# A change to a kernel

A Trainium2 kernel in Tile for eight cores. Each change is traced through the code before it is run; then its result is given, and at the end why.

## The inputs

From the reference program:

~~~python
kernel_name = 'mk_perceiver_d1_seqx_r2_32679e'
~~~

The reference program's inputs, by name, type and shape, before any split over the cores:

~~~text
x: bfloat16 [8, 128, 512]
ctx_1024: bfloat16 [8, 2048, 512]
L0_xattn_wq: bfloat16 [512, 512]
L0_xattn_bq: bfloat16 [512]
L0_xattn_wk: bfloat16 [512, 512]
L0_xattn_bk: bfloat16 [512]
L0_xattn_wv: bfloat16 [512, 512]
L0_xattn_bv: bfloat16 [512]
L0_xattn_wo: bfloat16 [512, 512]
L0_xattn_bo: bfloat16 [512]
L0_attn_Wq: bfloat16 [1024, 512]
L0_attn_Wk: bfloat16 [1024, 512]
L0_attn_Wv: bfloat16 [1024, 512]
L0_attn_Wo: bfloat16 [512, 1024]
L0_attn_lq1: bfloat16 [16, 32]
L0_attn_lk1: bfloat16 [16, 32]
L0_attn_lq2: bfloat16 [16, 32]
L0_attn_lk2: bfloat16 [16, 32]
L0_attn_rms_scale: bfloat16 [64]
L0_ffn_gate_w: bfloat16 [512, 8]
L0_ffn_gate_b: bfloat16 [8]
L0_ffn_expert_w: bfloat16 [8, 512, 512]
L0_ffn_expert_b: bfloat16 [8, 512]
~~~

## The kernel

This version passes the check below.

~~~python
from concourse import mybir
import concourse.bass as bass
from concourse.masks import make_identity
FP = mybir.dt.float32
BF = mybir.dt.bfloat16
AF = mybir.ActivationFunctionType
ALU = mybir.AluOpType
AX = mybir.AxisListType
ET = mybir.EngineType
CORES = ("core_a", "core_b", "hbm")
def input_shard_spec():
    return {"x": (CORES, None, None), "ctx_1024": (CORES, None, None)}
def kernel(tc, ins, outs):
    nc = tc.nc
    with tc.tile_pool(name="sb", bufs=1) as sb, tc.tile_pool(name="rot", bufs=2) as rot, \
            tc.tile_pool(name="ps", bufs=1, space=bass.MemoryType.PSUM) as ps:
        with tc.manual_schedule(engines={ET.PE, ET.DVE, ET.Activation, ET.Pool}):
            fin = compute(tc, nc, ins, sb, rot, ps)
        every = sb.tile([128, 2, 8, 256], BF, name="every", tag="PT2")
        with tc.collective(replica_groups=[list(range(8))], shared_outs=[every[:]], sems=2) as cc:
            for i in range(2):
                cc.remote_dma_broadcast_einops(every[:, i], fin[i][:], remote_sem=cc.sems[i], repeat="R p f -> S p R f")
            for i in range(2):
                cc.wait_inc(cc.sems[i], 16, acquire=[every[:, i]])
                nc.sync.dma_start(out=outs[0][:, :, i * 256:(i + 1) * 256].rearrange("r p f -> p r f"), in_=every[:, i])
def compute(tc, nc, ins, sb, rot, ps):
    x_d = ins["x"][0]
    ctx_d = ins["ctx_1024"][0]
    D, NCH = 512, 4
    SC = 32.0 ** -0.5
    V_, A_, G_, mm = nc.vector, nc.scalar, nc.gpsimd, nc.tensor.matmul
    def wtile(shape=(128, 512), dt=FP):
        return ps.tile(list(shape), dt, name="w", tag="w", bufs=2)
    def stile(shape=(128, 512), dt=FP):
        return ps.tile(list(shape), dt, name="s", tag="s", bufs=5)
    def otile(shape=(128, 512), dt=FP):
        return ps.tile(list(shape), dt, name="o", tag="o", bufs=1)
    def hslice(i):
        return slice(i * 256, (i + 1) * 256)
    def load_T(name, src, pieces=1):
        rows, cols = src.shape
        t = sb.tile([128, cols // 128, rows], BF, name=name, tag=name)
        r = rows // pieces
        for i in range(pieces):
            nc.sync.dma_start_transpose(out=t[:, :, i * r:(i + 1) * r], in_=src[i * r:(i + 1) * r, :])
        return t
    zz = sb.tile([128, 512], BF, name="zz")
    V_.memset(zz[:], 0.0)
    x_sb = sb.tile([128, D], BF, name="x_sb")
    A_.dma_start(out=x_sb[:], in_=x_d)
    A_.preload_act_table_set("natural_log_exp_and_others")
    bqk = sb.tile([128, 2, 4], BF, name="bqk")
    wk_d = ins["L0_xattn_wk"]
    wkT = sb.tile([128, 4, 512], BF, name="wkT")
    nc.sync.dma_start_transpose(out=wkT[:, :, 0:256], in_=wk_d[0:256, :])
    cT = [load_T("cT0", ctx_d[0:512, :])]
    with nc.allow_non_contiguous_dma(reason="small bias"):
        nc.sync.dma_start(out=bqk[:, 1], in_=ins["L0_xattn_bk"].rearrange("(m p) -> p m", p=128))
        nc.sync.dma_start_transpose(out=wkT[:, :, 256:512], in_=wk_d[256:512, :])
        wvT = load_T("wvT", ins["L0_xattn_wv"][:, :])
        wqT = load_T("wqT", ins["L0_xattn_wq"][:, :])
        nc.sync.dma_start(out=bqk[:, 0], in_=ins["L0_xattn_bq"].rearrange("(m p) -> p m", p=128))
    for c in range(1, NCH):
        cT.append(load_T(f"cT{c}", ctx_d[c * 512:(c + 1) * 512, :]))
    woT = load_T("woT", ins["L0_xattn_wo"][:, :])
    aqT = load_T("aqT", ins["L0_attn_Wq"][:, :])
    akT = load_T("akT", ins["L0_attn_Wk"][:, :])
    avT = load_T("avT", ins["L0_attn_Wv"][:, :])
    aoT = load_T("aoT", ins["L0_attn_Wo"][:, :])
    ident = sb.tile([128, 128], BF, name="ident")
    make_identity(nc, ident[:])
    V = [sb.tile([128, 16, 33], BF, name=f"V{i}") for i in range(16)]
    for i in range(16):
        G_.memset(V[i][:, :, 32:33], 1.0)
    maskn = sb.tile([128, 4, 128], BF, name="maskn")
    G_.memset(maskn[:], 0.0)
    G_.affine_select(out=maskn[:], in_=maskn[:], pattern=[[0, 4], [1, 128]], compare_op=ALU.is_ge,
                     fill=-30000.0, base=0, channel_multiplier=-1)
    maskf = maskn[:].rearrange("p a b -> p (a b)")
    bo_r = sb.tile([1, D], BF, name="bo_r")
    G_.dma_start(out=bo_r[:], in_=ins["L0_xattn_bo"].rearrange("(o d) -> o d", o=1))
    bv_bc = sb.tile([128, D], BF, name="bv_bc")
    G_.dma_start(out=bv_bc[:], in_=ins["L0_xattn_bv"].rearrange("(o d) -> o d", o=1).broadcast_to([128, D]))
    lq = []
    for n in ("lq1", "lk1", "lq2", "lk2"):
        t = sb.tile([1, 16, 32], BF, name=n)
        G_.dma_start(out=t[:], in_=ins["L0_attn_" + n].rearrange("(o h) d -> o h d", o=1))
        lq.append(t)
    identn = sb.tile([128, 128], BF, name="identn")
    G_.tensor_scalar(identn[:], ident[:], -1.0, None, op0=ALU.mult)
    gb_r = sb.tile([1, 8], BF, name="gb_r")
    G_.dma_start(out=gb_r[:], in_=ins["L0_ffn_gate_b"].rearrange("(o d) -> o d", o=1))
    gw = sb.tile([128, 4, 8], BF, name="gw")
    G_.dma_start(out=gw[:], in_=ins["L0_ffn_gate_w"].rearrange("(k p) e -> p k e", p=128))
    eb = sb.tile([8, D], BF, name="eb")
    G_.dma_start(out=eb[:], in_=ins["L0_ffn_expert_b"][:, :])
    rs = sb.tile([128, 1], BF, name="rs")
    for i in range(2):
        G_.dma_start(out=rs[i * 64:(i + 1) * 64], in_=ins["L0_attn_rms_scale"].rearrange("(p o) -> p o", o=1))
    pr = []
    for a, b in ((0, 1), (2, 3)):
        t = rot.tile([1, 16, 32], FP, name="pr", tag="t2")
        G_.tensor_tensor(out=t[:], in0=lq[a][:], in1=lq[b][:], op=ALU.mult)
        pr.append(t)
    eps = sb.tile([128, 1], FP, name="eps")
    V_.memset(eps[:], 1e-5)
    ones1 = sb.tile([1, 128], FP, name="ones1")
    V_.memset(ones1[:], 1.0)
    ones1b = sb.tile([1, 128], BF, name="ones1b")
    V_.memset(ones1b[:], 1.0)
    onec = sb.tile([128, 1], BF, name="onec")
    V_.memset(onec[:], 1.0)
    def warm(s, n):
        for _ in range(n):
            mm(s[:], lhsT=zz[:, 0:128], rhs=zz[:], start=True, stop=False, skip_group_check=True)
    def fill_mask(s):
        mm(s[:], lhsT=ident[:], rhs=maskf, start=True, stop=False, skip_group_check=True)
    def ln_stats(parts, name):
        st = sb.tile([128, len(parts), 6], FP, name=name + "st")
        mv = sb.tile([128, 2], FP, name=name + "mv")
        rstd = sb.tile([128, 1], FP, name=name + "rs")
        for i, p in enumerate(parts):
            V_.bn_stats(out=st[:, i], in_=p)
        V_.bn_aggr(out=mv[:], in_=st[:])
        A_.activation(rstd[:], mv[:, 1:2], AF.Ln, bias=eps[:], scale=1.0)
        A_.activation(rstd[:], rstd[:], AF.Exp, scale=-0.5)
        return mv, rstd
    def ln_apply_T(parts, mv, rstd, name):
        h = sb.tile([128, 512], BF, name=name + "h", tag="lnh")
        hT = sb.tile([128, 4, 128], BF, name=name + "hT", tag="lnhT")
        xc = sb.tile([128, 256], FP, name=name + "xc", tag="lnxc")
        nmr = sb.tile([128, 1], FP, name=name + "nmr")
        V_.tensor_scalar(xc[:], parts[0], mv[:, 0:1], None, op0=ALU.subtract)
        V_.scalar_tensor_tensor(out=nmr[:], in0=mv[:, 0:1], scalar=-1.0, in1=rstd[:], op0=ALU.mult, op1=ALU.mult)
        V_.tensor_scalar(h[:, hslice(0)], xc[:], rstd[:], None, op0=ALU.mult)
        A_.activation(h[:, hslice(1)], parts[1], AF.Identity, bias=nmr[:], scale=rstd[:])
        for i in range(2):
            p = (otile, stile)[i]((128, 2, 128), BF)
            for k in range(2):
                kk = i * 2 + k
                nc.tensor.transpose(p[:, k], h[:, kk * 128:(kk + 1) * 128], ident[:])
            V_.tensor_copy(hT[:, 2 * i:2 * i + 2], p[:])
        return hT
    warm(stile(), 9)
    qT = sb.tile([128, 4, 128], BF, name="qT")
    KT = [[sb.tile([128, 512], BF, name=f"KT{c}_{m}") for m in range(4)] for c in range(NCH)]
    PTc = [sb.tile([128, 16, 4, 128], BF, name=f"PT{c}", tag=f"PT{c}") for c in range(NCH)]
    bqkf = sb.tile([128, 2, 4], FP, name="bqkf")
    def K_mm(g):
        c, m = divmod(g, 4)
        kp = stile() if g < 2 else wtile()
        for k in range(4):
            mm(kp[:], lhsT=wkT[:, k, m * 128:(m + 1) * 128], rhs=cT[c][:, k], start=(k == 0), stop=(k == 3))
        return kp
    def K_unit(g, kp=None):
        c, m = divmod(g, 4)
        kp = kp or K_mm(g)
        if g < 4:
            A_.activation(KT[c][m][:], kp[:], AF.Identity, bias=bqkf[:, 1, m:m + 1])
        else:
            V_.tensor_scalar(KT[c][m][:], kp[:], bqkf[:, 1, m:m + 1], None, op0=ALU.add)
    def V_unit(kt):
        c, t = divmod(kt, 4)
        vp = wtile()
        for k in range(4):
            mm(vp[:], lhsT=cT[c][:, k, t * 128:(t + 1) * 128], rhs=wvT[:, k], start=(k == 0), stop=(k == 3))
        V_.tensor_tensor(out=V[kt][:, :, 0:32], in0=vp[:].rearrange("p (h d) -> p h d", d=32),
                         in1=bv_bc[:].rearrange("p (h d) -> p h d", d=32), op=ALU.add)
    def S_batch(g):
        c, m = divmod(g, 4)
        s = [stile() for _ in range(4)]
        for t in range(4):
            for j in range(4):
                r = slice(32 * j, 32 * j + 32)
                mm(s[j][:, t * 128:(t + 1) * 128], lhsT=KT[c][m][r, t * 128:(t + 1) * 128],
                   rhs=qT[r, m], start=True, stop=True)
        for j in range(4):
            A_.activation(PTc[c][:, m * 4 + j], s[j][:].rearrange("p (a b) -> p a b", b=128), AF.Exp, scale=SC)
    O = [None, None]
    okf = sb.tile([128, 64], BF, name="okf")
    okv = sb.tile([128, 64], FP, name="okv")
    okc = sb.tile([128, 64], FP, name="okc")
    rl = okv[:, 0:16].unsqueeze(2)
    def clamp(a, b):
        G_.tensor_scalar(okc[:, a:b], okv[:, a:b], 2.0 ** -60, 2.0 ** 60, op0=ALU.max, op1=ALU.min)
    def PV_unit(kt, g=0, heads=range(8)):
        c, t = divmod(kt, 4)
        if O[g] is None:
            O[g] = (otile, stile)[g]()
        for hh in heads:
            h = g * 8 + hh
            mm(O[g][:, hh * 33:(hh + 1) * 33], lhsT=PTc[c][:, h, t], rhs=V[kt][:, h],
               start=(kt == 0 and hh == 0), stop=(kt == 15), skip_group_check=True)
    mv, rstd = ln_stats([x_sb[:]], "ln1")
    kp01 = [K_mm(0), K_mm(1)]
    h1T = ln_apply_T([x_sb[:, hslice(0)], x_sb[:, hslice(1)]], mv, rstd, "ln1")
    V_.tensor_copy(bqkf[:, 1], bqk[:, 1])
    K_unit(0, kp01[0])
    K_unit(1, kp01[1])
    K_unit(2)
    K_unit(3)
    V_unit(0)
    V_.tensor_copy(bqkf[:, 0], bqk[:, 0])
    qp = stile((128, 4, 128))
    for m in range(4):
        for k in range(4):
            mm(qp[:, m], lhsT=wqT[:, k, m * 128:(m + 1) * 128], rhs=h1T[:, k], start=(k == 0), stop=(k == 3))
    V_.tensor_tensor(out=qT[:], in0=qp[:], in1=bqkf[:, 0].unsqueeze(2).broadcast_to([128, 4, 128]), op=ALU.add)
    V_unit(1)
    plan = ["V2 V3", "K4 V4", "K5 V5", "K6 V6", "K7 V7", "K8 V8", "K9 P0 P1 P2", "K10 V9", "K11 V10", "K12 V11",
            "K13 P3 P4 P5", "K14 V12", "K15 V13", "V14 P6 P7 P8", "V15 P9 P10 P11", ""]
    for g in range(16):
        S_batch(g)
        for u in plan[g].split():
            {"K": K_unit, "V": V_unit, "P": PV_unit}[u[0]](int(u[1:]))
        if g == 6:
            sm = [sb.tile([1, 16], FP, name=f"sm{i}") for i in range(2)]
            ex = [sb.tile([1, 16], FP, name=f"ex{i}") for i in range(2)]
            V_.reduce_sum(out=sm[0][:], in_=pr[0][:], axis=AX.X)
        if g == 7:
            V_.reduce_sum(out=sm[1][:], in_=pr[1][:], axis=AX.X)
        if g == 9:
            for i in range(2):
                A_.activation(ex[i][:], sm[i][:], AF.Exp)
        if g == 10:
            rsf = sb.tile([128, 1], FP, name="rsf")
            V_.tensor_scalar(rsf[:], rs[:], 1.0 - 0.8, None, op0=ALU.mult)
            lam1 = sb.tile([1, 2, 16], FP, name="lam1")
            V_.scalar_tensor_tensor(out=lam1[:, 0], in0=ex[0][:], scalar=0.8, in1=ex[1][:], op0=ALU.add, op1=ALU.subtract)
            V_.scalar_tensor_tensor(out=lam1[:, 1], in0=lam1[:, 0], scalar=-1.0, in1=lam1[:, 0], op0=ALU.mult, op1=ALU.max)
            V_.tensor_scalar(lam1[:, 1], lam1[:, 1], 1.0, None, op0=ALU.add)
            V_.reciprocal(lam1[:, 1], lam1[:, 1])
    ewt = [sb.tile([128, 4, 4, 512], BF, name=f"ew{i}", tag=f"PT{i}") for i in range(2)]
    ew = [ewt[e // 4][:, e % 4] for e in range(8)]
    for e in range(8):
        nc.sync.dma_start(out=ew[e], in_=ins["L0_ffn_expert_w"][e].rearrange("(k p) d -> p k d", p=128))
    co = sb.tile([128, 16, 32], BF, name="co")
    cof = co[:].rearrange("p h d -> p (h d)")
    coT = sb.tile([128, 4, 128], BF, name="coT")
    xw = [wtile((128, 256)) for _ in range(2)]
    def resid(i):
        mm(xw[i][:], lhsT=ident[:], rhs=x_sb[:, hslice(i)], start=True, stop=False, skip_group_check=True)
        mm(xw[i][:], lhsT=ones1b[:], rhs=bo_r[:, hslice(i)], start=False, stop=False, skip_group_check=True)
    def norm(g):
        og = O[g][:, 0:264].rearrange("p (h d) -> p h d", d=33)
        hs = slice(g * 8, g * 8 + 8)
        V_.reciprocal(rl[:, hs], og[:, :, 32:33])
        V_.tensor_tensor(out=co[:, hs], in0=og[:, :, 0:32], in1=rl[:, hs].broadcast_to([128, 8, 32]), op=ALU.mult)
    def tr(g):
        p = otile((128, 2, 128), BF)
        for k in range(2):
            kk = g * 2 + k
            nc.tensor.transpose(p[:, k], cof[:, kk * 128:(kk + 1) * 128], ident[:])
        V_.tensor_copy(coT[:, 2 * g:2 * g + 2], p[:])
    def wo(hg, i):
        mm(xw[i][:], lhsT=coT[:, hg], rhs=woT[:, hg, hslice(i)], start=False, stop=(hg == 3), skip_group_check=True)
    for kt in range(8):
        PV_unit(kt, 1)
    for kt in range(12, 16):
        PV_unit(kt, 0)
    norm(0)
    for kt in range(8, 12):
        PV_unit(kt, 1)
    for kt in range(12, 16):
        PV_unit(kt, 1, range(4))
    tr(0)
    for kt in range(12, 16):
        PV_unit(kt, 1, range(4, 8))
    norm(1)
    clamp(0, 16)
    resid(0)
    resid(1)
    lam2 = sb.tile([128, 2, 16], FP, name="lam2")
    lps = stile((128, 2, 16))
    mm(lps[:], lhsT=ones1[:], rhs=lam1[:], start=True, stop=True)
    A_.activation(lam2[:], lps[:], AF.Copy)
    lam, la = lam2[:, 0], lam2[:, 1]
    tr(1)
    S2 = [stile() for _ in range(4)]
    for i in range(2):
        wo(0, i)
        wo(1, i)
    for i in range(2):
        wo(2, i)
        wo(3, i)
    xwa = [p[:] for p in xw]
    mv, rstd = ln_stats(xwa, "ln2")
    for j in (0, 1, 2, 3, 0, 1, 2, 3):
        fill_mask(S2[j])
    h2T = ln_apply_T(xwa, mv, rstd, "ln2")
    x1h = sb.tile([128, D], BF, name="x1h")
    x1l = sb.tile([128, D], BF, name="x1l")
    for i in range(2):
        A_.activation(x1h[:, hslice(i)], xw[i][:], AF.Copy)
        V_.tensor_tensor(out=x1l[:, hslice(i)], in0=xw[i][:], in1=x1h[:, hslice(i)], op=ALU.subtract)
    aq = sb.tile([128, 8, 128], BF, name="aq")
    ak = sb.tile([128, 8, 128], BF, name="ak")
    V2 = sb.tile([128, 1024], BF, name="V2")
    P2 = sb.tile([128, 8, 4, 128], BF, name="P2", tag="PT3")
    def qk_unit(half, dst, w, pt, eng):
        p = pt((128, 4, 128))
        for kh in range(2):
            for mi in range(4):
                m = half * 4 + mi
                for k in range(2 * kh, 2 * kh + 2):
                    mm(p[:, mi], lhsT=w[:, k, m * 128:(m + 1) * 128], rhs=h2T[:, k],
                       start=(k == 0 and mi == 0), stop=(k == 3), skip_group_check=True)
        if eng is A_:
            A_.activation(dst[:, half * 4:half * 4 + 4], p[:], AF.Copy)
        else:
            V_.tensor_copy(dst[:, half * 4:half * 4 + 4], p[:])
    def v_unit(half, pt):
        p = pt()
        for k in range(4):
            mm(p[:], lhsT=h2T[:, k], rhs=avT[:, k, half * 512:(half + 1) * 512], start=(k == 0), stop=(k == 3))
        V_.tensor_tensor(out=V2[:, half * 512:(half + 1) * 512].rearrange("p (h d) -> p h d", d=64),
                         in0=p[:].rearrange("p (h d) -> p h d", d=64),
                         in1=la[:, half * 8:half * 8 + 8].unsqueeze(2).broadcast_to([128, 8, 64]), op=ALU.mult)
    def s2_unit(half, S):
        for mi in range(4):
            for j in range(4):
                r = slice(32 * j, 32 * j + 32)
                m = half * 4 + mi
                mm(S[j][:, mi * 128:(mi + 1) * 128], lhsT=ak[r, m], rhs=aq[r, m], start=False, stop=(mi == 3), skip_group_check=True)
        for j in (1, 3, 0, 2):
            A_.activation(P2[:, half * 4 + j], S[j][:].rearrange("p (a b) -> p a b", b=128), AF.Exp, scale=SC)
    oc = sb.tile([128, 16, 64], BF, name="oc")
    ocf = oc[:].rearrange("p h d -> p (h d)")
    ocT = sb.tile([128, 8, 128], BF, name="ocT")
    yw = None
    post = [None, None]
    def pv2(half):
        hs = slice(half * 8, half * 8 + 8)
        Lp = [wtile((128, 8)) for _ in range(2)]
        Oh = [(otile if half == 0 and i == 0 else stile)() for i in range(2)]
        r2 = sb.tile([128, 8], FP, name=f"r2{half}")
        l1s = sb.tile([128, 8], FP, name=f"l1s{half}")
        t2 = rot.tile([128, 512], BF, name="t2", tag="t2b")
        for comp in (1, 0):
            for j in (comp, comp + 2):
                for mi in range(4):
                    hl = 2 * mi + j // 2
                    mm(Lp[comp][:, hl:hl + 1], lhsT=P2[:, half * 4 + j, mi], rhs=onec[:],
                       start=(j < 2 and mi == 0), stop=True, skip_group_check=True)
            if comp == 1:
                ks = slice(16 + half * 16, 24 + half * 16)
                V_.reciprocal(okv[:, ks], Lp[1][:])
                V_.tensor_tensor(out=r2[:], in0=okv[:, ks], in1=lam[:, hs], op=ALU.mult)
            else:
                V_.tensor_tensor(out=r2[:], in0=r2[:], in1=Lp[0][:], op=ALU.mult)
                A_.activation(okv[:, half * 16 + 24:half * 16 + 32], Lp[0][:], AF.Copy)
                V_.tensor_tensor(out=l1s[:], in0=Lp[0][:], in1=la[:, hs], op=ALU.mult)
                G_.tensor_tensor(out=l1s[:], in0=l1s[:], in1=l1s[:], op=ALU.mult)
                clamp(16 + half * 16, 32 + half * 16)
            for j in (comp, comp + 2):
                for mi in range(4):
                    hl = 2 * mi + j // 2
                    h = half * 8 + hl
                    mm(Oh[comp][:, hl * 64:(hl + 1) * 64], lhsT=P2[:, half * 4 + j, mi], rhs=V2[:, h * 64:(h + 1) * 64],
                       start=(j < 2 and mi == 0), stop=(comp == 1), skip_group_check=True)
        V_.tensor_tensor(out=t2[:].rearrange("p (h d) -> p h d", d=64), in0=Oh[1][:].rearrange("p (h d) -> p h d", d=64),
                         in1=r2[:].unsqueeze(2).broadcast_to([128, 8, 64]), op=ALU.mult)
        sq = rot.tile([128, 8, 64], BF, name="sq", tag="sq")
        post[half] = (Oh[0], t2, sq, l1s)
    def sub2(half):
        o, t2, sq, l1s = post[half]
        mm(o[:], lhsT=identn[:], rhs=t2[:], start=False, stop=True, skip_group_check=True)
        A_.activation(sq[:], o[:].rearrange("p (h d) -> p h d", d=64), AF.Square)
    def rms2(half):
        o, t2, sq, l1s = post[half]
        ss = okv[:, 48 + half * 8:56 + half * 8]
        V_.reduce_sum(out=ss, in_=sq[:], axis=AX.X)
        V_.scalar_tensor_tensor(out=ss, in0=l1s[:], scalar=64e-5, in1=ss, op0=ALU.mult, op1=ALU.add)
        rr = sb.tile([128, 8], FP, name=f"rr{half}")
        A_.activation(rr[:], ss, AF.Ln, scale=1.0 / 64)
        A_.activation(rr[:], rr[:], AF.Exp, scale=-0.5)
        clamp(48 + half * 8, 56 + half * 8)
        return rr
    def oc2(half, rr):
        o = post[half][0]
        V_.tensor_tensor(out=oc[:, half * 8:half * 8 + 8], in0=o[:].rearrange("p (h d) -> p h d", d=64),
                         in1=rr[:].unsqueeze(2).broadcast_to([128, 8, 64]), op=ALU.mult)
    def tr2(half):
        p = stile((128, 4, 128), BF)
        for k in range(4):
            kk = half * 4 + k
            nc.tensor.transpose(p[:, k], ocf[:, kk * 128:(kk + 1) * 128], ident[:])
        A_.activation(ocT[:, half * 4:half * 4 + 2], p[:, 0:2], AF.Copy, scale=rsf[:])
        V_.tensor_scalar(ocT[:, half * 4 + 2:half * 4 + 4], p[:, 2:4], rsf[:], None, op0=ALU.mult)
    qk_unit(0, aq, aqT, otile, A_)
    qk_unit(0, ak, akT, stile, V_)
    qk_unit(1, aq, aqT, wtile, V_)
    s2_unit(0, S2)
    qk_unit(1, ak, akT, wtile, V_)
    v_unit(0, otile)
    S3 = [stile() for _ in range(4)]
    for j in (1, 3, 0, 2):
        fill_mask(S3[j])
    s2_unit(1, S3)
    pv2(0)
    v_unit(1, stile)
    pv2(1)
    x2w = [wtile((128, 256)) for _ in range(2)]
    yw = stile()
    sub2(0)
    for i in range(2):
        mm(x2w[i][:], lhsT=ident[:], rhs=x1h[:, hslice(i)], start=True, stop=False, skip_group_check=True)
        mm(x2w[i][:], lhsT=ident[:], rhs=x1l[:, hslice(i)], start=False, stop=False, skip_group_check=True)
    sub2(1)
    rr0 = rms2(0)
    rr1 = rms2(1)
    V_.tensor_tensor(out=okf[:], in0=okv[:], in1=okc[:], op=ALU.is_equal)
    flag = sb.tile([1, 1], mybir.dt.int32, name="flag")
    fp = otile((1, 64))
    mm(fp[:], lhsT=onec[:], rhs=okf[:], start=True, stop=True)
    oc2(0, rr0)
    oc2(1, rr1)
    fs = sb.tile([1, 64], FP, name="fs")
    fa = sb.tile([1, 1], FP, name="fa")
    A_.activation(fs[:], fp[:], AF.Copy, accum_out=fa[:])
    A_.activation(flag[:], fa[:], AF.Copy)
    warm(yw, 8)
    tr2(0)
    tr2(1)
    for i in range(2):
        for k in range(4):
            mm(x2w[i][:], lhsT=ocT[:, k], rhs=aoT[:, k, hslice(i)], start=False, stop=False, skip_group_check=True)
    for i in range(2):
        for k in range(4, 8):
            mm(x2w[i][:], lhsT=ocT[:, k], rhs=aoT[:, k, hslice(i)], start=False, stop=(k == 7), skip_group_check=True)
    rv = nc.values_load(flag[:], engines=[ET.PE, ET.DVE, ET.Activation], min_val=0, max_val=8192)
    with tc.If(rv < 8192):
        mm(x2w[0][:, 0:128], lhsT=ident[:], rhs=ident[:], start=True, stop=True, skip_group_check=True)
        A_.activation(oc[:, 0], x2w[0][:, 0:64], AF.Copy)
        V_.tensor_copy(h2T[:, 0], oc[:, 0:2])
    x2a = [p[:] for p in x2w]
    mv, rstd = ln_stats(x2a, "ln3")
    warm(yw, 6)
    h3T = ln_apply_T(x2a, mv, rstd, "ln3")
    gp = stile((128, 8))
    mm(gp[:], lhsT=ones1b[:], rhs=gb_r[:], start=True, stop=False, skip_group_check=True)
    for k in range(4):
        mm(gp[:], lhsT=h3T[:, k], rhs=gw[:, k], start=False, stop=(k == 3), skip_group_check=True)
    gm = sb.tile([128, 1], FP, name="gm")
    V_.reduce_max(out=gm[:], in_=gp[:], axis=AX.X, negate=True)
    ge = sb.tile([128, 8], FP, name="ge")
    gs = sb.tile([128, 1], FP, name="gs")
    A_.activation(ge[:], gp[:], AF.Exp, bias=gm[:], accum_out=gs[:])
    V_.tensor_scalar(gs[:], gs[:], 0.1, None, op0=ALU.mult)
    wsel = sb.tile([128, 8], FP, name="wsel")
    ws = sb.tile([128, 1], FP, name="ws")
    V_.scalar_tensor_tensor(out=wsel[:], in0=ge[:], scalar=gs[:], in1=ge[:], op0=ALU.is_ge, op1=ALU.mult, accum_out=ws[:])
    wz = sb.tile([128, 1], FP, name="wz")
    V_.scalar_tensor_tensor(out=wz[:], in0=ws[:], scalar=0.0, in1=ws[:], op0=ALU.is_equal, op1=ALU.add)
    V_.reciprocal(wz[:], wz[:])
    wb = sb.tile([128, 8], BF, name="wb")
    V_.tensor_scalar(wb[:], wsel[:], wz[:], None, op0=ALU.mult)
    V_.tensor_scalar(wsel[:], wsel[:], wz[:], None, op0=ALU.mult)
    wT = sb.tile([8, 128], BF, name="wT")
    fin = [sb.tile([128, 256], BF, name=f"fin{i}") for i in range(2)]
    ys = []
    def ffn_mm(n):
        i, e = divmod(n, 8)
        y = (otile if n in (7, 13) else stile)((128, 256))
        for k in range(4):
            mm(y[:], lhsT=h3T[:, k], rhs=ew[e][:, k, hslice(i)], start=(k == 0), stop=(k == 3))
        ys.append(y)
    for n in range(5):
        ffn_mm(n)
    wTp = otile((8, 128), BF)
    nc.tensor.transpose(wTp[:], wb[:], ident[:])
    base = sb.tile([128, 2, 256], FP, name="base", tag="cT1")
    ffn_mm(5)
    tmps = [sb.tile([128, 4, 256], FP, name=f"tmp{i}", tag=f"cT{2 + i}") for i in range(2)]
    used = {"z": 0, "pacc": 0, "accA": 0, "accB": 0}
    def ptile(tag):
        k = list(used).index(tag)
        used[tag] += 1
        return tmps[k // 2][:, k % 2 * 2 + used[tag] % 2]
    z0, z3 = ptile("z"), ptile("z")
    A_.activation(z0, ys[0][:], AF.Copy, scale=wsel[:, 0:1])
    A_.activation(wT[:], wTp[:], AF.Copy)
    A_.activation(z3, ys[3][:], AF.Copy, scale=wsel[:, 3:4])
    P0 = ptile("pacc")
    G_.tensor_tensor(out=P0, in0=z0, in1=z3, op=ALU.add)
    for i in range(2):
        mm(x2w[i][:], lhsT=wT[:], rhs=eb[:, hslice(i)], start=False, stop=True, skip_group_check=True)
        A_.activation(base[:, i], x2w[i][:], AF.Copy)
    P1 = ptile("pacc")
    G_.tensor_tensor(out=P1, in0=P0, in1=base[:, 0], op=ALU.add)
    for i in range(2):
        A = B = C = None
        P = base[:, 1] if i else P1
        for e in range(8):
            n = i * 8 + e
            w = wsel[:, e:e + 1]
            y = ys[n][:]
            if e in (0, 3):
                if i == 1:
                    z = ptile("z")
                    A_.activation(z, y, AF.Copy, scale=w)
                    p2 = ptile("pacc")
                    G_.tensor_tensor(out=p2, in0=z, in1=P, op=ALU.add)
                    P = p2
            elif e in (1, 2):
                t = ptile("acc" + "AB"[e - 1])
                V_.tensor_scalar(t, y, w, None, op0=ALU.mult)
                A, B = (t, B) if e == 1 else (A, t)
            elif e == 4:
                t = ptile("accB")
                V_.scalar_tensor_tensor(out=t, in0=y, scalar=w, in1=B, op0=ALU.mult, op1=ALU.add)
                B = t
            else:
                t = ptile("accA" if e != 6 else "accB")
                V_.scalar_tensor_tensor(out=t, in0=y, scalar=w, in1=A if e != 6 else B, op0=ALU.mult, op1=ALU.add)
                if e == 6:
                    B = t
                else:
                    A = t
                if e == (7, 5)[i]:
                    t = ptile("accB")
                    V_.tensor_tensor(out=t, in0=B, in1=P, op=ALU.add)
                    B = t
            if n + 6 < 16:
                ffn_mm(n + 6)
        V_.tensor_tensor(out=fin[i][:], in0=A, in1=B, op=ALU.add)
    return fin
~~~

## The check

Each version is built for the chip and then run in the instruction-level simulator with its race detector on. The run must end, and the outputs must be finite and agree with the reference within bounds. A version can fail by a data race, a semaphore race, a deadlock, NaN or inf, wrong values, a read of memory that it has not written, or a refusal by the build. The simulator fills memory that was never written with NaN and refuses most reads of bytes that still belong to an earlier tile. Tile gives a tile its slot at its first write; tiles of one tag take their slots in the order in which the code first writes them, while other ready work may be reordered; a deadlock over slots is found when the kernel is built.

## Change 1, to the kernel above

~~~diff
--- before.py
+++ after.py
@@ -75,7 +75,7 @@
     maskn = sb.tile([128, 4, 128], BF, name="maskn")
     G_.memset(maskn[:], 0.0)
     G_.affine_select(out=maskn[:], in_=maskn[:], pattern=[[0, 4], [1, 128]], compare_op=ALU.is_ge,
-                     fill=-30000.0, base=0, channel_multiplier=-1)
+                     fill=-1e30, base=0, channel_multiplier=-1)
     maskf = maskn[:].rearrange("p a b -> p (a b)")
     bo_r = sb.tile([1, D], BF, name="bo_r")
     G_.dma_start(out=bo_r[:], in_=ins["L0_xattn_bo"].rearrange("(o d) -> o d", o=1))
@@ -295,24 +295,24 @@
         V_.tensor_tensor(out=x1l[:, hslice(i)], in0=xw[i][:], in1=x1h[:, hslice(i)], op=ALU.subtract)
     aq = sb.tile([128, 8, 128], BF, name="aq")
     ak = sb.tile([128, 8, 128], BF, name="ak")
-    V2 = sb.tile([128, 1024], BF, name="V2")
+    V2 = sb.tile([128, 1024], BF, name="Vs")
     P2 = sb.tile([128, 8, 4, 128], BF, name="P2", tag="PT3")
-    def qk_unit(half, dst, w, pt, eng):
+    def qk_unit(half, dst, w, pt, eng, hT):
         p = pt((128, 4, 128))
         for kh in range(2):
             for mi in range(4):
                 m = half * 4 + mi
                 for k in range(2 * kh, 2 * kh + 2):
-                    mm(p[:, mi], lhsT=w[:, k, m * 128:(m + 1) * 128], rhs=h2T[:, k],
+                    mm(p[:, mi], lhsT=w[:, k, m * 128:(m + 1) * 128], rhs=hT[:, k],
                        start=(k == 0 and mi == 0), stop=(k == 3), skip_group_check=True)
         if eng is A_:
             A_.activation(dst[:, half * 4:half * 4 + 4], p[:], AF.Copy)
         else:
             V_.tensor_copy(dst[:, half * 4:half * 4 + 4], p[:])
-    def v_unit(half, pt):
+    def v_unit(half, pt, hT):
         p = pt()
         for k in range(4):
-            mm(p[:], lhsT=h2T[:, k], rhs=avT[:, k, half * 512:(half + 1) * 512], start=(k == 0), stop=(k == 3))
+            mm(p[:], lhsT=hT[:, k], rhs=avT[:, k, half * 512:(half + 1) * 512], start=(k == 0), stop=(k == 3))
         V_.tensor_tensor(out=V2[:, half * 512:(half + 1) * 512].rearrange("p (h d) -> p h d", d=64),
                          in0=p[:].rearrange("p (h d) -> p h d", d=64),
                          in1=la[:, half * 8:half * 8 + 8].unsqueeze(2).broadcast_to([128, 8, 64]), op=ALU.mult)
@@ -387,52 +387,131 @@
             nc.tensor.transpose(p[:, k], ocf[:, kk * 128:(kk + 1) * 128], ident[:])
         A_.activation(ocT[:, half * 4:half * 4 + 2], p[:, 0:2], AF.Copy, scale=rsf[:])
         V_.tensor_scalar(ocT[:, half * 4 + 2:half * 4 + 4], p[:, 2:4], rsf[:], None, op0=ALU.mult)
-    qk_unit(0, aq, aqT, otile, A_)
-    qk_unit(0, ak, akT, stile, V_)
-    qk_unit(1, aq, aqT, wtile, V_)
+    def softmax_rows(parts, Pm, l, name):
+        n = len(parts)
+        mx = rot.tile([128, 4], FP, name=name + "mx", tag="emx")
+        nb = rot.tile([128, 1], FP, name=name + "nb", tag="enb")
+        for c in range(n):
+            V_.reduce_max(out=mx[:, c:c + 1], in_=parts[c], axis=AX.X)
+        V_.reduce_max(out=nb[:], in_=mx[:, 0:n], axis=AX.X)
+        V_.tensor_scalar(nb[:], nb[:], -SC, None, op0=ALU.mult)
+        for c in range(n):
+            A_.activation(Pm[c], parts[c], AF.Exp, scale=SC, bias=nb[:], accum_out=l[:, c:c + 1])
+    def exact():
+        scr = sb.tile([128, 2, 16, 128], BF, name="scr", tag="PT3")
+        Pm, Pt = scr[:, 0], scr[:, 1]
+        lx = sb.tile([128, 4], FP, name="lx")
+        rx = sb.tile([128, 3], FP, name="rx")
+        for h in range(16):
+            m, j = divmod(h, 4)
+            r = slice(32 * j, 32 * j + 32)
+            s = [stile() for _ in range(4)]
+            for c in range(4):
+                mm(s[c][:], lhsT=qT[r, m], rhs=KT[c][m][r], start=True, stop=True)
+            softmax_rows([t[:] for t in s], [Pm[:, 4 * c:4 * c + 4].rearrange("p a b -> p (a b)") for c in range(4)], lx, f"ex{h}")
+            for c in range(4):
+                p = stile((128, 4, 128), BF)
+                for t in range(4):
+                    nc.tensor.transpose(p[:, t], Pm[:, 4 * c + t], ident[:])
+                V_.tensor_copy(Pt[:, 4 * c:4 * c + 4], p[:])
+            o = otile((128, 33))
+            for kt in range(16):
+                mm(o[:], lhsT=Pt[:, kt], rhs=V[kt][:, h], start=(kt == 0), stop=(kt == 15))
+            V_.reciprocal(rx[:, 0:1], o[:, 32:33])
+            V_.tensor_scalar(co[:, h], o[:, 0:32], rx[:, 0:1], None, op0=ALU.mult)
+        for g in range(2):
+            tr(g)
+        x1a = [p[:] for p in x2w]
+        for i in range(2):
+            mm(x1a[i], lhsT=ident[:], rhs=x_sb[:, hslice(i)], start=True, stop=False, skip_group_check=True)
+            mm(x1a[i], lhsT=ones1b[:], rhs=bo_r[:, hslice(i)], start=False, stop=False, skip_group_check=True)
+            for k in range(4):
+                mm(x1a[i], lhsT=coT[:, k], rhs=woT[:, k, hslice(i)], start=False, stop=(k == 3), skip_group_check=True)
+        mv, rstd = ln_stats(x1a, "ln2e")
+        hT = ln_apply_T(x1a, mv, rstd, "ln2e")
+        for i in range(2):
+            A_.activation(x1h[:, hslice(i)], x1a[i], AF.Copy)
+            V_.tensor_tensor(out=x1l[:, hslice(i)], in0=x1a[i], in1=x1h[:, hslice(i)], op=ALU.subtract)
+        for half in range(2):
+            qk_unit(half, aq, aqT, stile, V_, hT)
+            qk_unit(half, ak, akT, stile, V_, hT)
+            v_unit(half, stile, hT)
+        la2 = sb.tile([128, 16], FP, name="la2")
+        V_.scalar_tensor_tensor(out=la2[:], in0=la, scalar=64e-5, in1=la, op0=ALU.mult, op1=ALU.mult)
+        of = sb.tile([128, 2, 64], FP, name="of")
+        for h in range(16):
+            for comp in range(2):
+                m, j = divmod(2 * h + comp, 4)
+                r = slice(32 * j, 32 * j + 32)
+                s = stile((128, 128))
+                mm(s[:], lhsT=maskn[:, 0], rhs=ident[:], start=True, stop=False, skip_group_check=True)
+                mm(s[:], lhsT=aq[r, m], rhs=ak[r, m], start=False, stop=True, skip_group_check=True)
+                softmax_rows([s[:]], [Pm[:, comp]], lx, f"es{h}{comp}")
+                V_.reciprocal(rx[:, comp:comp + 1], lx[:, 0:1])
+                p = stile((128, 128), BF)
+                nc.tensor.transpose(p[:], Pm[:, comp], ident[:])
+                V_.tensor_copy(Pt[:, comp], p[:])
+                o = otile((128, 64))
+                mm(o[:], lhsT=Pt[:, comp], rhs=V2[:, h * 64:(h + 1) * 64], start=True, stop=True)
+                V_.tensor_scalar(of[:, comp], o[:], rx[:, comp:comp + 1], None, op0=ALU.mult)
+            V_.tensor_scalar(of[:, 1], of[:, 1], lam[:, h:h + 1], None, op0=ALU.mult)
+            V_.tensor_tensor(out=of[:, 0], in0=of[:, 0], in1=of[:, 1], op=ALU.subtract)
+            V_.tensor_tensor(out=of[:, 1], in0=of[:, 0], in1=of[:, 0], op=ALU.mult)
+            V_.reduce_sum(out=rx[:, 2:3], in_=of[:, 1], axis=AX.X)
+            V_.tensor_tensor(out=rx[:, 2:3], in0=rx[:, 2:3], in1=la2[:, h:h + 1], op=ALU.add)
+            A_.activation(rx[:, 2:3], rx[:, 2:3], AF.Ln, scale=1.0 / 64)
+            A_.activation(rx[:, 2:3], rx[:, 2:3], AF.Exp, scale=-0.5)
+            V_.tensor_scalar(oc[:, h], of[:, 0], rx[:, 2:3], None, op0=ALU.mult)
+        x1_to_x2()
+        for half in range(2):
+            tr2(half)
+        wo2()
+    def x1_to_x2():
+        for i in range(2):
+            mm(x2w[i][:], lhsT=ident[:], rhs=x1h[:, hslice(i)], start=True, stop=False, skip_group_check=True)
+            mm(x2w[i][:], lhsT=ident[:], rhs=x1l[:, hslice(i)], start=False, stop=False, skip_group_check=True)
+    def wo2():
+        for half in range(2):
+            for i in range(2):
+                for k in range(half * 4, half * 4 + 4):
+                    mm(x2w[i][:], lhsT=ocT[:, k], rhs=aoT[:, k, hslice(i)], start=False, stop=(k == 7), skip_group_check=True)
+    qk_unit(0, aq, aqT, otile, A_, h2T)
+    qk_unit(0, ak, akT, stile, V_, h2T)
+    qk_unit(1, aq, aqT, wtile, V_, h2T)
     s2_unit(0, S2)
-    qk_unit(1, ak, akT, wtile, V_)
-    v_unit(0, otile)
+    qk_unit(1, ak, akT, wtile, V_, h2T)
+    v_unit(0, otile, h2T)
     S3 = [stile() for _ in range(4)]
     for j in (1, 3, 0, 2):
         fill_mask(S3[j])
     s2_unit(1, S3)
     pv2(0)
-    v_unit(1, stile)
+    v_unit(1, stile, h2T)
     pv2(1)
     x2w = [wtile((128, 256)) for _ in range(2)]
     yw = stile()
     sub2(0)
-    for i in range(2):
-        mm(x2w[i][:], lhsT=ident[:], rhs=x1h[:, hslice(i)], start=True, stop=False, skip_group_check=True)
-        mm(x2w[i][:], lhsT=ident[:], rhs=x1l[:, hslice(i)], start=False, stop=False, skip_group_check=True)
+    x1_to_x2()
     sub2(1)
     rr0 = rms2(0)
     rr1 = rms2(1)
+    oc2(0, rr0)
+    oc2(1, rr1)
+    warm(yw, 8)
     V_.tensor_tensor(out=okf[:], in0=okv[:], in1=okc[:], op=ALU.is_equal)
+    tr2(0)
+    tr2(1)
     flag = sb.tile([1, 1], mybir.dt.int32, name="flag")
+    fs = sb.tile([1, 64], FP, name="fs")
+    fa = sb.tile([1, 1], FP, name="fa")
     fp = otile((1, 64))
     mm(fp[:], lhsT=onec[:], rhs=okf[:], start=True, stop=True)
-    oc2(0, rr0)
-    oc2(1, rr1)
-    fs = sb.tile([1, 64], FP, name="fs")
-    fa = sb.tile([1, 1], FP, name="fa")
     A_.activation(fs[:], fp[:], AF.Copy, accum_out=fa[:])
     A_.activation(flag[:], fa[:], AF.Copy)
-    warm(yw, 8)
-    tr2(0)
-    tr2(1)
-    for i in range(2):
-        for k in range(4):
-            mm(x2w[i][:], lhsT=ocT[:, k], rhs=aoT[:, k, hslice(i)], start=False, stop=False, skip_group_check=True)
-    for i in range(2):
-        for k in range(4, 8):
-            mm(x2w[i][:], lhsT=ocT[:, k], rhs=aoT[:, k, hslice(i)], start=False, stop=(k == 7), skip_group_check=True)
+    wo2()
     rv = nc.values_load(flag[:], engines=[ET.PE, ET.DVE, ET.Activation], min_val=0, max_val=8192)
     with tc.If(rv < 8192):
-        mm(x2w[0][:, 0:128], lhsT=ident[:], rhs=ident[:], start=True, stop=True, skip_group_check=True)
-        A_.activation(oc[:, 0], x2w[0][:, 0:64], AF.Copy)
-        V_.tensor_copy(h2T[:, 0], oc[:, 0:2])
+        exact()
     x2a = [p[:] for p in x2w]
     mv, rstd = ln_stats(x2a, "ln3")
     warm(yw, 6)
~~~

### Trace

1. The diff, in order.
 - Mask fill: `-30000.0` becomes `-1e30` in BF `maskn`.
 - `V2` is renamed from name "V2" to "Vs", which gives it a tag of its own.
 - `qk_unit` and `v_unit` take an argument `hT`.
 - New `softmax_rows` (rot tags emx, enb) and `exact` (scr on tag PT3; new lx, rx, la2, of; ln2e tiles; PSUM tags s and o; writes to x2w).
 - `x1_to_x2` and `wo2` collect lines that were inline.
 - Tail: oc2, `warm(yw, 8)` and tr2 move before the `fp` matmul.
 - The body of `tc.If(rv < 8192)` becomes `exact()`.

2. Mask value. Does -1e30 make inf or NaN? BF has fp32's exponent range, so the value is finite. `fill_mask` multiplies by `ident`: one product of -1e30, the others zero. The first loop fills each S2 bank twice, but both matmuls have `start=True`, so the second overwrites. The Exp sees about -1.8e29 and gives 0, as it did for -5303. Every column keeps its diagonal key (f >= p), so the sums stay positive. Closed.

3. The rename. `V = [... name=f"V{i}"]` includes a tile named "V2", so the old `V2` shared that tag with one buffer. `exact` reads `V[kt]` for kt 0 to 15, V[2] among them. With "Vs" the new tile does not evict V[2]. Its writer is `v_unit` (0 and 1) before `pv2` reads each half. Closed by the name.

4. SBUF space, in bytes per partition.
 - Weights and transposes: zz and x_sb 2048, wkT/wvT/wqT/woT 16384, cT 16384, aqT/akT/avT/aoT 32768: 67584.
 - V 16896, KT 16384, PT tags 65536: 166400.
 - Maskn, bo_r, bv_bc, eb 4096; lq 4096; rot t2 4096; ln tags 3072: 181760.
 - qT, co, coT 3072; x1h, x1l, aq, ak 6144; Vs 2048; oc, ocT 4096; t2b, sq 4096; fin 1024: 202240.
 - Ident and identn 512, ones 768, ok tiles 640, fs and wT 512: 204672.
 - Small padded tiles including of (512), la2, lx, rx, emx, enb: about 2700.
 The sum is near 207400. The Trainium skill's SBUF page gives about 208 KiB usable, 212992, so roughly 5.5 KB stay free. scr is 2*16*128*2 = 8192 bytes in PT3's 16384-byte slot. Closed.

5. Moved tail, PSUM tag o. Order of writers: Oh[0] of half 0, then `fp`. `fp` needs Oh[0] released by `oc2(0)`, which now comes earlier in the code. `fp` is written on PE after the tr2 transposes; they need only `oc`, which DVE has produced by then. ACT runs tr2's copies, then `fs`, then `flag`. No cycle. `okf` is still written from `okv` and `okc` after both rms2 calls and before the matmul that reads it. Closed.

6. Tag s in the tail. `yw` is first written by `warm(yw, 8)`, before the tr2 tiles, in both versions. Slots freed by earlier reads serve tr2(0) and tr2(1). Closed.

7. Slots inside `exact`. `yw` holds one s slot up to `warm(yw, 6)`, and x2w holds both w slots. Does head 0 fit? Four s tiles take the other four. All four `reduce_max` and all four Exp reads stand before the first transpose tile `p`, so each p takes a slot whose readers come earlier. Head 7 and head 15 repeat this; p's reader is the DVE copy before the next head. Tag o carries `o`, released by two DVE reads, then `tr`. `ln_apply_T` takes one o and one s. qk and v use s; nothing asks for w. No deadlock shows.

8. Engines and operands in the branch. `values_load` names PE, DVE and Activation. The body issues mm/transpose, V_ and A_ only: no `clamp`, no `G_`, no DMA. qk_unit is called with `V_`. Row slices `r` match between `qT[r, m]` and `KT[c][m][r]`. Transpose outputs are BF as their inputs are. No DVE instruction takes two PSUM tensors: `x1l` uses x1a and SBUF x1h. Legal.

9. Row tiles in one bank. `maskn[:, 0]` spans 128 rows, then `aq[r, m]` spans 32, into the same s tile. The second adds to the first in queue order. The PSUM page warns of concurrent writes from different row tiles of one tiling mode; the 128-row write covers all row groups, so the 32-row matmul shares one with it. Successive heads are parted by the Exp and DVE reads that release the slot. Closed.

10. Mask orientation. `lhsT=maskn[:, 0], rhs=ident` gives its transpose, s[query, key] = maskn[key, query]; `lhsT=aq` also puts queries on rows. They agree. `la2 = 64e-5*la*la` stands beside the squares of an output scaled by la, the same epsilon as `rms2`. Consistent.

11. Names and first writes. `scr`: Pm is written by Exp, Pt by copy, before their reads. P2's last reads are in pv2(1), before scr. `hT` reuses lnhT after h2T's last reader, `v_unit(1)`. cT1 to cT3 are not read in the branch, so base and tmps are safe. `x1_to_x2` and `wo2` are defined before `exact` is called.

12. x2w after the branch. `exact` ends with x1_to_x2 (`start=True`) and wo2 (`stop` at k 7), leaving the state of the untaken path, so the later `wT` matmul with `start=False` adds correctly on both. If every okv lies within the clamp, flag is 64*128 = 8192 and the branch is skipped.

13. Weighing. No fault was met. The riskiest access is `V[kt][:, h]` for kt = 2 in the branch, closed by `name="Vs"`; next is the four-tile s allocation beside `yw`, closed by the reads in `softmax_rows` before the transposes. What remains is how the builder handles so long a conditional body. The forecast is a pass.

Verdict before the run: it passes the check (chance of passing: 82 in 100).

### Result

The version deadlocked.

~~~text
concourse.bass_interp.DeadlockException: Deadlock detected!
Tile s_1548 (needed by I-1544, BassTileConditionalBlock from kernel.py::513) is waiting for a slot of tag 's' (without tag= or offset=, a tile's tag is its name) of pool 'ps' (bufs=5); only 1 of that tag's slots is held (by s_1463), but this control-flow block can't start until as many are free as its body uses.
If the tiles on a line above must be live at the same time, raise bufs= for their tag or give some of them another tag.
Core 0, ins I-3368, InstBNStats from kernel.py::123 deadlocked waiting for instruction I-3360, InstMatmult from kernel.py::477 to complete in instruction I-3368
Core 0, ins I-3368, InstBNStats from kernel.py::123 deadlocked waiting for instruction I-1544, BassTileConditionalBlock from kernel.py::513 to start in instruction I-3368
Core 0, ins I-3369, InstBNStats from kernel.py::123 deadlocked waiting for instruction I-3364, InstMatmult from kernel.py::477 to complete in instruction I-3369
Core 0, ins I-3369, InstBNStats from kernel.py::123 deadlocked waiting for instruction I-3368, InstBNStats from kernel.py::123 to start in instruction I-3369
Core 0, ins I-3370, InstBNStatsAggregate from kernel.py::124 deadlocked waiting for instruction I-3368, InstBNStats from kernel.py::123 to complete in instruction I-3370
Core 0, ins I-3370, InstBNStatsAggregate from kernel.py::124 deadlocked waiting for instruction I-3369, InstBNStats from kernel.py::123 to complete in instruction I-3370
Core 0, ins I-3371, InstActivation from kernel.py::125 deadlocked waiting for instruction I-3370, InstBNStatsAggregate from kernel.py::124 to complete in instruction I-3371
Core 0, ins I-3371, InstActivation from kernel.py::125 deadlocked waiting for instruction I-1544, BassTileConditionalBlock from kernel.py::513 to start in instruction I-3371
Core 0, ins I-3372, InstActivation from kernel.py::126 deadlocked waiting for instruction I-3371, InstActivation from kernel.py::125 to complete in instruction I-3372
[cut]
~~~

## Trying a fix

The message says that the conditional block I-1544, which needs `s_1548`, cannot start until as many slots of tag `s` are free as its body uses; `bufs=5`, one held by `s_1463`. The held tile is likely `yw`: written by `warm(yw, 8)` before the branch and by `warm(yw, 6)` after it. In `exact()` each head takes four `stile()` tiles, then four `p` tiles, so the body rotates through all five slots. Four are free; the fifth waits for a matmul behind the block. The `InstBNStats` waits are downstream; the list is cut. The call `exact()` set this off, since the old body took no `s` tile. A repair must end `yw` before the branch; a fresh tile for the later `warm` does so. `x2w` also crosses, but the body asks for no `w` slot.

~~~diff
--- before.py
+++ after.py
@@ -515,5 +515,5 @@
     x2a = [p[:] for p in x2w]
     mv, rstd = ln_stats(x2a, "ln3")
-    warm(yw, 6)
+    warm(stile(), 6)
     h3T = ln_apply_T(x2a, mv, rstd, "ln3")
     gp = stile((128, 8))
~~~

The last use of `yw` becomes `warm(yw, 8)`, and the other tail tiles of tag `s` have readers before the branch, so all five slots can be free when the block starts. The fresh tile is write-only, like that of `warm(stile(), 9)`, and is first written after the block. PSUM and SBUF totals stay the same. The remaining risk is a second fault hidden in the long body or in its other tags. Chance of passing: 86 in 100.

The patched version passed the check.

The run confirms that ending the life of `yw` before the branch lets the block start; the patched version was not run on a chip. The patch cures the fault for the check, and keeps the whole change and both warm-ups, giving up only that they share one tile. That a repair must end `yw` before the branch was too strong: by the message, a body that used at most four slots of tag `s` could start beside it. Raising `bufs` would not: 2, 5 and 1 banks already fill PSUM's eight.

## Why change 1 failed

The deciding rule comes from the message: a conditional block starts only when as many slots of a tag are free as its body asks for, beyond those that tiles used in it already hold, as `x2w` does. Where `tc.manual_schedule` keeps PE's written order, as here, a tile that PE writes on both sides of the block and that is not used in it cannot give up its slot before the block, so with a body that uses all the slots of that tag each waits for the other. Before the change the body of `tc.If(rv < 8192)` created no tile, so a tile living across it did no harm.

On a chip. The build stops while the instructions are being ordered, so no program exists and nothing reaches a chip.

The trace in hindsight. Step 7 went wrong. It saw the right tile: "`yw` holds one s slot up to `warm(yw, 6)`", and then counted "the other four" as enough, letting each `p` reuse a slot freed within the body. It assumed that it is enough for slots to be handed out one by one inside the conditional, as in straight-line code, and left out that the block cannot start until as many are free as its body uses. The printed code gave the warning: a tile of tag `s` written before and after the `If`, and a body that uses `s` heavily under `bufs=5`.

Step 13 ranked the `s` allocation beside `yw` second and declared it closed by the reads in `softmax_rows`, which bear only on reuse inside the body. They say nothing about when the block may start.

Step 9 says that the 32-row matmul shares a row group with the 128-row one. That is not shown to be an ordering rule, and no run tested it separately; the patched version leaves those lines as they are.

To carry over. When a conditional body gains tile allocations, count for each tag the slots its body uses, add every tile of that tag written before the block and used after it but not in it, and compare the sum with `bufs`; here five plus `yw` exceeded five.
